# Layer-2 attention: how the per-tile sums are turned in PSUM bank 7, and where the turned sums and the node maxima sit there

A Trainium2 kernel in raw Bass, reviewed for correctness before it was run.

## The reference

~~~python
import numpy as np
import jax
import jax.numpy as jnp
def _softmax(x, axis=-1):
    return jax.nn.softmax(x, axis=axis)
def _gelu(x):
    return jax.nn.gelu(x, approximate=True)
def _silu(x):
    return jax.nn.silu(x)
def _sigmoid(x):
    return jax.nn.sigmoid(x)
def _layernorm(x, axis=-1, eps=1e-05):
    m = jnp.mean(x, axis=axis, keepdims=True)
    v = jnp.var(x, axis=axis, keepdims=True)
    return (x - m) / jnp.sqrt(v + eps)
def _scatter_add(tgt, idx, src, axis=0):
    return tgt.at[idx].add(src)
def _segment_sum(src, seg, n):
    return jax.ops.segment_sum(src, seg, n)
kernel_name = 'mk_gnn_preln_d4_gnn_r32_c9dfab'
def setup_inputs(seed: int=0):
    np.random.seed(seed)
    _w = jnp.asarray
    def _rec_inputs():
        import jax
        import jax.numpy as jnp
        _gk = jax.random.key(seed)
        x = -0.0003713 + 1 * jax.random.normal(jax.random.fold_in(_gk, 1), (3125, 128), jnp.float32)
        _s = jax.random.randint(jax.random.fold_in(_gk, 2), (50000,), 0, 3125, jnp.int32)
        _d = jax.random.randint(jax.random.fold_in(_gk, 3), (50000,), 0, 3125, jnp.int32)
        _loop = jnp.arange(3125, dtype=jnp.int32)
        src = jnp.concatenate([_s, _d, _loop])
        dst = jnp.concatenate([_d, _s, _loop])
        _o = jnp.argsort(dst, stable=True)
        src = src[_o]
        dst = dst[_o]
        edge_attr_64 = jax.random.uniform(jax.random.fold_in(_gk, 12), (103125, 64), jnp.float32, 0.0, 1)
        return (x, src, dst, edge_attr_64)
    x, src, dst, edge_attr_64 = _rec_inputs()
    def _L0_gnn_setup():
        import jax, jax.numpy as jnp
        import numpy as np
        N_NODES = 3125
        N_EDGES = 50000
        F_IN = 128
        H1 = 128
        H2 = 128
        def _gcn_norm(edge_index, num_nodes):
            loop = jnp.arange(num_nodes, dtype=edge_index.dtype)
            row = jnp.concatenate([edge_index[0], loop])
            col = jnp.concatenate([edge_index[1], loop])
            ones = jnp.ones_like(col, dtype=jnp.float32)
            deg = jax.ops.segment_sum(ones, col, num_segments=num_nodes)
            dinv = jnp.where(deg > 0, 1.0 / jnp.sqrt(deg), 0.0)
            norm = dinv[row] * dinv[col]
            return (row, col, norm)
        def _gcn_conv(x, W, b, row, col, norm, num_nodes):
            h = x @ W
            msg = h[row] * norm[:, None]
            out = jax.ops.segment_sum(msg, col, num_segments=num_nodes)
            return out + b
        key = jax.random.key(seed)
        k1, k2, k3, k4 = jax.random.split(key, 4)
        x = jax.random.normal(k1, (N_NODES, F_IN), dtype=jnp.float32)
        edge_index = jax.random.randint(k2, (2, N_EDGES), 0, N_NODES, dtype=jnp.int64)
        W1 = jax.random.normal(k3, (F_IN, H1), dtype=jnp.float32) / np.sqrt(F_IN)
        b1 = jnp.zeros((H1,), dtype=jnp.float32)
        W2 = jax.random.normal(k4, (H1, H2), dtype=jnp.float32) / np.sqrt(H1)
        b2 = jnp.zeros((H2,), dtype=jnp.float32)
        return {'x': x, 'edge_index': edge_index, 'W1': W1, 'b1': b1, 'W2': W2, 'b2': b2}
    _L0_gnn_all = _L0_gnn_setup()
    _L0_gnn_in = {k: v for k, v in _L0_gnn_all.items() if k in ('W1', 'b1', 'W2', 'b2')}
    del _L0_gnn_all
    def _L1_gnn_setup():
        import jax, jax.numpy as jnp
        import numpy as np
        N_NODES = 3125
        N_EDGES = 50000
        IN_CH = 128
        HEADS = 4
        OUT_CH = 32
        key = jax.random.key(seed)
        k1, k2, k3, k4 = jax.random.split(key, 4)
        x = jax.random.normal(k1, (N_NODES, IN_CH), dtype=jnp.float32)
        edge_index = jax.random.randint(k2, (2, N_EDGES), 0, N_NODES, dtype=jnp.int64)
        W = jax.random.normal(k3, (IN_CH, HEADS * OUT_CH), dtype=jnp.float32) * (1.0 / np.sqrt(IN_CH))
        att = jax.random.normal(k4, (HEADS, OUT_CH), dtype=jnp.float32)
        return {'x': x, 'edge_index': edge_index, 'W': W, 'att': att}
    _L1_gnn_all = _L1_gnn_setup()
    _L1_gnn_in = {k: v for k, v in _L1_gnn_all.items() if k in ('W', 'att')}
    del _L1_gnn_all
    def _L2_gnn_setup():
        import jax, jax.numpy as jnp
        import numpy as np
        N, E, D, H = (3125, 50000, 128, 2)
        NEG_SLOPE = 0.2
        EPS = 1e-16
        def _segment_softmax(alpha, seg, num_segments):
            m = jax.ops.segment_max(alpha, seg, num_segments=num_segments)
            a = jnp.exp(alpha - m[seg])
            z = jax.ops.segment_sum(a, seg, num_segments=num_segments)
            return a / (z[seg] + EPS)
        key = jax.random.key(seed)
        ks = jax.random.split(key, 12)
        s = 1.0 / np.sqrt(D)
        return {'x': jax.random.normal(ks[0], (N, D), jnp.float32), 'edge_index': jax.random.randint(ks[1], (2, E), 0, N, jnp.int64), 'gamma': jnp.ones((D,), jnp.float32), 'beta': jnp.zeros((D,), jnp.float32), 'Wl': jax.random.normal(ks[2], (D, H * D), jnp.float32) * s, 'bl': jnp.zeros((H * D,), jnp.float32), 'Wr': jax.random.normal(ks[3], (D, H * D), jnp.float32) * s, 'br': jnp.zeros((H * D,), jnp.float32), 'att': jax.random.normal(ks[4], (H, D), jnp.float32) * s, 'res_W': jax.random.normal(ks[5], (D, D), jnp.float32) * s, 'bias': jnp.zeros((D,), jnp.float32)}
    _L2_gnn_all = _L2_gnn_setup()
    _L2_gnn_in = {k: v for k, v in _L2_gnn_all.items() if k in ('gamma', 'beta', 'Wl', 'bl', 'Wr', 'br', 'att', 'res_W', 'bias')}
    del _L2_gnn_all
    def _L3_gnn_setup():
        import jax, jax.numpy as jnp
        import numpy as np
        N, P, Fdim, K = (3125, 31250, 128, 64)
        NRI, NRA = (3, 2)
        def ssp(x):
            return jax.nn.softplus(x) - jnp.log(2.0)
        def residual(x, W1, b1, W2, b2):
            return x + ssp(ssp(x) @ W1 + b1) @ W2 + b2
        key = jax.random.key(seed)
        ks = jax.random.split(key, 20)
        s = 1.0 / np.sqrt(Fdim)
        inp = {'x': jax.random.normal(ks[0], (N, Fdim), jnp.float32), 'rbf': jax.random.uniform(ks[1], (P, K), jnp.float32), 'idx_i': jax.random.randint(ks[2], (P,), 0, N), 'idx_j': jax.random.randint(ks[3], (P,), 0, N), 'k2f_W': jax.random.normal(ks[4], (K, Fdim), jnp.float32) / np.sqrt(K), 'Wi': jax.random.normal(ks[5], (Fdim, Fdim), jnp.float32) * s, 'bi': jnp.zeros((Fdim,), jnp.float32), 'Wj': jax.random.normal(ks[6], (Fdim, Fdim), jnp.float32) * s, 'bj': jnp.zeros((Fdim,), jnp.float32), 'res_int_W1': jax.random.normal(ks[7], (NRI, Fdim, Fdim), jnp.float32) * s, 'res_int_b1': jnp.zeros((NRI, Fdim), jnp.float32), 'res_int_W2': jax.random.normal(ks[8], (NRI, Fdim, Fdim), jnp.float32) * s, 'res_int_b2': jnp.zeros((NRI, Fdim), jnp.float32), 'dense_W': jax.random.normal(ks[9], (Fdim, Fdim), jnp.float32) * s, 'dense_b': jnp.zeros((Fdim,), jnp.float32), 'u': jnp.ones((Fdim,), jnp.float32), 'res_at_W1': jax.random.normal(ks[10], (NRA, Fdim, Fdim), jnp.float32) * s, 'res_at_b1': jnp.zeros((NRA, Fdim), jnp.float32), 'res_at_W2': jax.random.normal(ks[11], (NRA, Fdim, Fdim), jnp.float32) * s, 'res_at_b2': jnp.zeros((NRA, Fdim), jnp.float32)}
        return inp
    _L3_gnn_all = _L3_gnn_setup()
    _L3_gnn_in = {k: v for k, v in _L3_gnn_all.items() if k in ('k2f_W', 'Wi', 'bi', 'Wj', 'bj', 'res_int_W1', 'res_int_b1', 'res_int_W2', 'res_int_b2', 'dense_W', 'dense_b', 'u', 'res_at_W1', 'res_at_b1', 'res_at_W2', 'res_at_b2')}
    del _L3_gnn_all
    return {'x': x, 'src': src, 'dst': dst, 'edge_attr_64': edge_attr_64, 'L0_gnn_W1': _L0_gnn_in['W1'], 'L0_gnn_b1': _L0_gnn_in['b1'], 'L0_gnn_W2': _L0_gnn_in['W2'], 'L0_gnn_b2': _L0_gnn_in['b2'], 'L1_gnn_W': _L1_gnn_in['W'], 'L1_gnn_att': _L1_gnn_in['att'], 'L2_gnn_gamma': _L2_gnn_in['gamma'], 'L2_gnn_beta': _L2_gnn_in['beta'], 'L2_gnn_Wl': _L2_gnn_in['Wl'], 'L2_gnn_bl': _L2_gnn_in['bl'], 'L2_gnn_Wr': _L2_gnn_in['Wr'], 'L2_gnn_br': _L2_gnn_in['br'], 'L2_gnn_att': _L2_gnn_in['att'], 'L2_gnn_res_W': _L2_gnn_in['res_W'], 'L2_gnn_bias': _L2_gnn_in['bias'], 'L3_gnn_k2f_W': _L3_gnn_in['k2f_W'], 'L3_gnn_Wi': _L3_gnn_in['Wi'], 'L3_gnn_bi': _L3_gnn_in['bi'], 'L3_gnn_Wj': _L3_gnn_in['Wj'], 'L3_gnn_bj': _L3_gnn_in['bj'], 'L3_gnn_res_int_W1': _L3_gnn_in['res_int_W1'], 'L3_gnn_res_int_b1': _L3_gnn_in['res_int_b1'], 'L3_gnn_res_int_W2': _L3_gnn_in['res_int_W2'], 'L3_gnn_res_int_b2': _L3_gnn_in['res_int_b2'], 'L3_gnn_dense_W': _L3_gnn_in['dense_W'], 'L3_gnn_dense_b': _L3_gnn_in['dense_b'], 'L3_gnn_u': _L3_gnn_in['u'], 'L3_gnn_res_at_W1': _L3_gnn_in['res_at_W1'], 'L3_gnn_res_at_b1': _L3_gnn_in['res_at_b1'], 'L3_gnn_res_at_W2': _L3_gnn_in['res_at_W2'], 'L3_gnn_res_at_b2': _L3_gnn_in['res_at_b2']}
def reference(x, src, dst, edge_attr_64, L0_gnn_W1, L0_gnn_b1, L0_gnn_W2, L0_gnn_b2, L1_gnn_W, L1_gnn_att, L2_gnn_gamma, L2_gnn_beta, L2_gnn_Wl, L2_gnn_bl, L2_gnn_Wr, L2_gnn_br, L2_gnn_att, L2_gnn_res_W, L2_gnn_bias, L3_gnn_k2f_W, L3_gnn_Wi, L3_gnn_bi, L3_gnn_Wj, L3_gnn_bj, L3_gnn_res_int_W1, L3_gnn_res_int_b1, L3_gnn_res_int_W2, L3_gnn_res_int_b2, L3_gnn_dense_W, L3_gnn_dense_b, L3_gnn_u, L3_gnn_res_at_W1, L3_gnn_res_at_b1, L3_gnn_res_at_W2, L3_gnn_res_at_b2):
    import jax
    import jax.numpy as jnp
    def _L0_gnn_ref(x, edge_index, W1, b1, W2, b2):
        import jax, jax.numpy as jnp
        import numpy as np
        N_NODES = 3125
        N_EDGES = 50000
        F_IN = 128
        H1 = 128
        H2 = 128
        def _gcn_norm(edge_index, num_nodes):
            loop = jnp.arange(num_nodes, dtype=edge_index.dtype)
            row = jnp.concatenate([edge_index[0], loop])
            col = jnp.concatenate([edge_index[1], loop])
            ones = jnp.ones_like(col, dtype=jnp.float32)
            deg = jax.ops.segment_sum(ones, col, num_segments=num_nodes)
            dinv = jnp.where(deg > 0, 1.0 / jnp.sqrt(deg), 0.0)
            norm = dinv[row] * dinv[col]
            return (row, col, norm)
        def _gcn_conv(x, W, b, row, col, norm, num_nodes):
            h = x @ W
            msg = h[row] * norm[:, None]
            out = jax.ops.segment_sum(msg, col, num_segments=num_nodes)
            return out + b
        N = x.shape[0]
        row, col, norm = _gcn_norm(edge_index, N)
        h = jax.nn.relu(_gcn_conv(x, W1, b1, row, col, norm, N))
        h = _gcn_conv(h, W2, b2, row, col, norm, N)
        return jax.nn.softmax(h, axis=1)
    def _L1_gnn_ref(x, edge_index, W, att):
        import jax, jax.numpy as jnp
        import numpy as np
        N_NODES = 3125
        N_EDGES = 50000
        IN_CH = 128
        HEADS = 4
        OUT_CH = 32
        N = x.shape[0]
        row, col = (edge_index[0], edge_index[1])
        projected = (x @ W).reshape(N, HEADS, OUT_CH)
        src = projected[row]
        dst = projected[col]
        scores = jnp.tanh(src + dst)
        scores = jnp.einsum('ehc,hc->eh', scores, att)
        scores = jnp.exp(scores - jnp.max(scores, axis=0, keepdims=True))
        out = jax.ops.segment_sum(src * scores[:, :, None], col, num_segments=N)
        normalizer = jax.ops.segment_sum(scores, col, num_segments=N)
        out = out / jnp.maximum(normalizer, 1e-12)[:, :, None]
        return out.reshape(N, HEADS * OUT_CH)
    def _L2_gnn_ref(x, edge_index, gamma, beta, Wl, bl, Wr, br, att, res_W, bias):
        import jax, jax.numpy as jnp
        import numpy as np
        N, E, D, H = (3125, 50000, 128, 2)
        NEG_SLOPE = 0.2
        EPS = 1e-16
        def _segment_softmax(alpha, seg, num_segments):
            m = jax.ops.segment_max(alpha, seg, num_segments=num_segments)
            a = jnp.exp(alpha - m[seg])
            z = jax.ops.segment_sum(a, seg, num_segments=num_segments)
            return a / (z[seg] + EPS)
        n = x.shape[0]
        residual = x
        mu = x.mean(-1, keepdims=True)
        var = ((x - mu) ** 2).mean(-1, keepdims=True)
        h = (x - mu) * jax.lax.rsqrt(var + 1e-05) * gamma + beta
        h = jax.nn.relu(h)
        xl = (h @ Wl + bl).reshape(n, H, D)
        xr = (h @ Wr + br).reshape(n, H, D)
        src, dst = (edge_index[0], edge_index[1])
        e = jax.nn.leaky_relu(xl[src] + xr[dst], NEG_SLOPE)
        alpha = jnp.einsum('ehd,hd->eh', e, att)
        alpha = _segment_softmax(alpha, dst, n)
        msg = xl[src] * alpha[..., None]
        out = jax.ops.segment_sum(msg, dst, num_segments=n)
        out = out.mean(axis=1)
        out = out + h @ res_W + bias
        return residual + out
    def _L3_gnn_ref(x, rbf, idx_i, idx_j, k2f_W, Wi, bi, Wj, bj, res_int_W1, res_int_b1, res_int_W2, res_int_b2, dense_W, dense_b, u, res_at_W1, res_at_b1, res_at_W2, res_at_b2):
        import jax, jax.numpy as jnp
        import numpy as np
        N, P, Fdim, K = (3125, 31250, 128, 64)
        NRI, NRA = (3, 2)
        def ssp(x):
            return jax.nn.softplus(x) - jnp.log(2.0)
        def residual(x, W1, b1, W2, b2):
            return x + ssp(ssp(x) @ W1 + b1) @ W2 + b2
        n = x.shape[0]
        xa = ssp(x)
        g = rbf @ k2f_W
        xi = xa @ Wi + bi
        msg = g * (xa @ Wj + bj)[idx_j]
        xj = jax.ops.segment_sum(msg, idx_i, num_segments=n)
        m = xi + xj
        for l in range(NRI):
            m = residual(m, res_int_W1[l], res_int_b1[l], res_int_W2[l], res_int_b2[l])
        m = ssp(m)
        out = u * x + m @ dense_W + dense_b
        for l in range(NRA):
            out = residual(out, res_at_W1[l], res_at_b1[l], res_at_W2[l], res_at_b2[l])
        return out
    edge_index = jnp.stack([src, dst])
    h = jnp.maximum(_layernorm(x, axis=-1), 0.0)
    x = x + _L0_gnn_ref(h, edge_index, L0_gnn_W1, L0_gnn_b1, L0_gnn_W2, L0_gnn_b2)
    h = jnp.maximum(_layernorm(x, axis=-1), 0.0)
    x = x + _L1_gnn_ref(h, edge_index, L1_gnn_W, L1_gnn_att)
    h = jnp.maximum(_layernorm(x, axis=-1), 0.0)
    x = x + _L2_gnn_ref(h, edge_index, L2_gnn_gamma, L2_gnn_beta, L2_gnn_Wl, L2_gnn_bl, L2_gnn_Wr, L2_gnn_br, L2_gnn_att, L2_gnn_res_W, L2_gnn_bias)
    h = jnp.maximum(_layernorm(x, axis=-1), 0.0)
    x = x + _L3_gnn_ref(h, edge_attr_64, src, dst, L3_gnn_k2f_W, L3_gnn_Wi, L3_gnn_bi, L3_gnn_Wj, L3_gnn_bj, L3_gnn_res_int_W1, L3_gnn_res_int_b1, L3_gnn_res_int_W2, L3_gnn_res_int_b2, L3_gnn_dense_W, L3_gnn_dense_b, L3_gnn_u, L3_gnn_res_at_W1, L3_gnn_res_at_b1, L3_gnn_res_at_W2, L3_gnn_res_at_b2)
    return x
_drawn_inputs = setup_inputs
def setup_inputs(seed=0):
    import zlib
    import numpy as np
    out = dict(_drawn_inputs(seed))
    spreads = {'L0_gnn_b1': (0.0, 0.8),
     'L0_gnn_b2': (0.0, 0.8),
     'L2_gnn_gamma': (1.0, 0.2),
     'L2_gnn_beta': (0.0, 0.1),
     'L2_gnn_bl': (0.0, 0.1),
     'L2_gnn_br': (0.0, 0.8),
     'L2_gnn_bias': (0.0, 0.1),
     'L3_gnn_bi': (0.0, 0.487),
     'L3_gnn_bj': (0.0, 0.1),
     'L3_gnn_res_int_b1': (0.0, 0.54),
     'L3_gnn_res_int_b2': (0.0, 0.276),
     'L3_gnn_dense_b': (0.0, 0.416),
     'L3_gnn_u': (1.0, 0.2),
     'L3_gnn_res_at_b1': (0.0, 0.55),
     'L3_gnn_res_at_b2': (0.0, 0.335)}
    factors = {'L0_gnn_W1': 8.0, 'L0_gnn_W2': 8.0, 'L2_gnn_Wr': 7.302}
    for name, (base, spread) in spreads.items():
        noise = np.random.default_rng([zlib.crc32(name.encode()), seed]).standard_normal(out[name].shape)
        drawn = base * np.exp(spread * noise) if base else spread * noise
        out[name] = jnp.asarray(drawn.astype(out[name].dtype))
    for name, factor in factors.items():
        out[name] = (out[name] * factor).astype(out[name].dtype)
    return out
~~~

## The kernel before

This version failed with a data race:

~~~text
PsumBankConflict: PSUM bank conflict (core 0): PE WRITE(bank7) and the earlier PE WRITE(bank7) both use PSUM bank 7, partitions 0-31, and nothing orders them: the earlier instruction is PE instruction #8788 and engine PE is only synchronized with PE instructions through #8776. PSUM collision: two Tensor Engine matmuls from different row tiles (stationary operands at SBUF partitions 0 and 32, tiling mode 32x128) write the same PSUM bank quadrant (partitions 0-127 and 0-127) without ordering. The PE array runs different row tiles of one tiling mode concurrently; on trn2 this is NRT error 1004 (PSUM_COLLISION) at 4 or more fp32 columns per matmul and silently wrong sums at 1-2 columns. Order the two with a semaphore wait, or put them on different banks. (neuron-cc's scheduler fences such pairs, in a pass concourse does not run; Tile serializes the accesses to each PSUM bank.)
Prior Instruction I-17716 :  PE Matmult out=[dt.float32@bank7_set:[[512, 128], [1, 20]]] in=[dt.float32@ident_set:[[128, 20], [1, 20]], dt.float32@tile_rows0_set:[[256, 20], [1, 128]]] start_tensor_calc=True stop_tensor_calc=True is_transpose=True tile_size=(32, 128) tile_position=(0, 0) 
[cut]
~~~

Parts that the change does not touch are left out, as marked.

~~~python
from contextlib import ExitStack
import numpy as np
import concourse.bass as bass
from concourse import mybir
ALU = mybir.AluOpType
ACT = mybir.ActivationFunctionType
AX = mybir.AxisListType
F32 = mybir.dt.float32
I32 = mybir.dt.int32
BF16 = mybir.dt.bfloat16
FP16 = mybir.dt.float16
P = 128
F = 128
WIN = 20
PARTS = 3
WROWS = WIN * PARTS
HROWS = 64
SUB = 4
TILE = P * SUB
RING = 4
DIGIT = 64
COUNT = 2 * SUB
ROUND = 1.5 * 2 ** 23
FAR = 2.0 ** 100
NEAR = 2.0 ** 97
CHUNK = 512
BANKS = 8
GROUP = 24
BATCH = 4
LN_EPS = 1e-5
# ... lines 31 to 59 left out
class Kernel:
# ... lines 61 to 65 left out
    def sb(self, name, shape, dt=F32):
        return self.ctx.enter_context(self.nc.sbuf_tensor(name, shape, dt))
class Heads:
    def __init__(self, k, layer, heads, stride, tiles):
        self.heads, self.stride, self.cells = heads, stride, heads * stride
        self.zs = 1 if layer == 1 else heads
        self.att = [k.sb(f"att_cells{layer}_{h}", [F, self.cells]) for h in range(self.zs)]
# ... lines 73 to 76 left out
class Stage:
# ... lines 78 to 80 left out
    def sem(self, name):
        s = self.ctx.enter_context(self.nc.semaphore(f"{self.name}_{name}"))
# ... lines 83 to 103 left out
def load_everything(k):
    nc, ins = k.nc, k.ins
    B, T, N = k.blocks, k.tiles, k.n_nodes
    k.bank = [k.ctx.enter_context(nc.psum_tensor(f"bank{i}", [P, CHUNK], F32)) for i in range(BANKS)]
# ... lines 108 to 156 left out
    k.always = k.sb("always", [P, 1])
    k.ident = k.sb("ident", [P, P])
    k.ones = k.sb("ones", [P, P])
    k.lower = k.sb("lower", [P, P])
# ... lines 161 to 171 left out
    k.raised = [k.msg[i][:, :, :].rearrange("p j f -> p (j f)") for i in range(2)]
    k.tile_rows = [k.sb(f"tile_rows{i}", [k.soft2.cells, HEADS2 * F]) for i in range(2)]
    k.top_cells = [k.sb(f"top_cells{i}", [k.soft2.cells, WIN]) for i in range(2)]
    k.counts = [a[:, :, :].rearrange("p a n -> p (a n)").bitcast(FP16)[:, 0:GROUP * k.cells].rearrange(
# ... lines 176 to 183 left out
    k.table1 = nc.dram_tensor("table1", [N, F], F32).ap()
    k.table2 = nc.dram_tensor("table2", [N, 2 * F], F32).ap()
    k.parts1 = nc.dram_tensor("parts1", [N, PARTS, F], BF16).ap()
    k.parts2 = nc.dram_tensor("parts2", [N, PARTS, 2 * F], BF16).ap()
    k.isd = nc.dram_tensor("isd", [N], F32).ap()
    k.local_rows = nc.dram_tensor("local_rows", [T, TILE], BF16).ap()
    k.sums = [[nc.dram_tensor(f"sums{i}_{j}", [N + P, F], F32).ap() for j in range(SUB)] for i in range(2)]
    k.all_counts = nc.dram_tensor("counts", [T, P, k.cells], FP16).ap()
# ... lines 192 to 222 left out
    with Stage(k, "setup") as st:
        loaded, made, done, flat = st.sem("loaded"), st.sem("made"), st.sem("done"), st.sem("flat")
        cast = st.sem("cast")
        with st.block() as block:
# ... lines 227 to 234 left out
            def _(pool):
                pool.iota(k.iota_i[:, :], pattern=[[1, k.cells]], base=0, channel_multiplier=0).then_inc(made, 1)
                pool.iota(k.iota_pi[:, :], pattern=[[0, 1]], base=0, channel_multiplier=1).then_inc(made, 1)
                one, two = k.soft1, k.soft2
                pool.memset(k.ident[:, :], 0.0)
                pool.memset(k.ones[:, :], 1.0)
                pool.memset(k.lower[:, :], 1.0)
# ... lines 242 to 254 left out
                pool.wait_ge(flat, 1)
                pool.affine_select(out=k.ident[:, :], in_=k.ident[:, :], compare_op=ALU.not_equal, fill=1.0,
                                   base=0, pattern=[[-1, P]], channel_multiplier=1)
                pool.affine_select(out=k.lower[:, :], in_=k.lower[:, :], compare_op=ALU.is_ge, fill=0.0,
# ... lines 259 to 263 left out
                for a in (one, two):
                    pool.affine_select(out=a.far[:, :].rearrange("p (h n) -> p h n", h=a.heads),
                                       in_=a.far[:, :].rearrange("p (h n) -> p h n", h=a.heads),
                                       compare_op=ALU.not_equal, fill=FAR, base=0,
                                       pattern=[[0, a.heads], [-PARTS, a.stride]], channel_multiplier=1)
                    pool.affine_select(out=a.place[:, :], in_=a.place[:, :], compare_op=ALU.not_equal, fill=1.0,
                                       base=0, pattern=[[-1, WIN]], channel_multiplier=1)
# ... lines 271 to 281 left out
                for a in (one, two):
                    pool.affine_select(out=a.far[:, :], in_=a.far[:, :], compare_op=ALU.not_equal, fill=-FAR,
                                       base=-WROWS, pattern=[[0, a.cells]], channel_multiplier=1)
                    pool.affine_select(out=a.place[:, :], in_=a.place[:, :], compare_op=ALU.not_equal, fill=1.0,
                                       base=-a.stride, pattern=[[-1, WIN]], channel_multiplier=1)
                pool.affine_select(out=one.own[:, :].rearrange("p (h c) -> p h c", h=HEADS1),
                                   in_=one.own[:, :].rearrange("p (h c) -> p h c", h=HEADS1),
# ... lines 289 to 300 left out
            def _(pe):
                pe.wait_ge(loaded, 16 * len(loads))
                pe.wait_ge(made, 3)
                pe.transpose(k.bank[1][:, 0:HEADS2], k.att2_rows[:, :],
                             k.ident[0:HEADS2, 0:HEADS2]).then_inc(done, 1)
            @block.vector
            def _(dve):
# ... lines 308 to 352 left out
def store_local_rows(k):
# ... lines 354 to 356 left out
    with Stage(k, "locals") as st:
        turned, copied, stored = st.sem("turned"), st.sem("copied"), st.sem("stored")
        with st.block() as block:
            @block.tensor
            def _(pe):
                for b in range(blocks):
                    n = min(P, cols - b * P)
                    pe.transpose(k.bank[b][0:n, 0:P], k.local[:, b * P:b * P + n], k.ident[:, :]).then_inc(turned, 1)
            @block.scalar
            def _(act):
# ... lines 367 to 436 left out
def to_feature_major(k, name, src, dst, func=None, scale=1.0, bias=0.0):
    def product(pe, c, bank):
        lo, hi = chunks(k.n_nodes)[c]
        for b in range(lo // P, hi // P):
            mm = pe.transpose(bank[:, b * P - lo:(b + 1) * P - lo], src[:, b, :], k.ident[:, :])
        return mm
    def take(act, c, bank):
# ... lines 444 to 448 left out
def add_to_nodes(k, name, src, dst):
    def product(pe, c, bank):
        lo, hi = chunks(k.n_nodes)[c]
        for b in range(lo // P, hi // P):
            mm = pe.transpose(bank[:, b * P - lo:(b + 1) * P - lo], src[:, b * P:(b + 1) * P], k.ident[:, :])
        return mm
    def take(dve, c, bank):
# ... lines 456 to 486 left out
def store_parts(k, name, rows, rest, parts, table):
    width = rows.shape[1] // k.blocks
    groups = [(b, min(b + 5, k.blocks)) for b in range(0, k.blocks, 5)]
    G = len(groups)
# ... lines 491 to 522 left out
def layer_norm(k, name, src, dst, relu):
    B = k.blocks
# ... lines 525 to 951 left out
                    def copy_rows(t):
                        act.wait_ge(rows_ready, t.t + 1)
                        wait_count(act, msg_ready, t.t - 1)
                        act.copy(k.zact[t.two][:, 0, :], k.bank[2 + t.two][:, :]).then_inc(copied, 1)
                    def copy_out(t):
                        act.wait_ge(joined, t.t + 1)
                        for j in range(SUB):
                            wait_count(act, scattered[t.two][j], (half_rounds(t) - 1) * 16)
                        act.copy(out_rows(t).rearrange("p j f -> p (j f)"),
                                 k.bank[4 + t.two][:, :]).then_inc(out_ready, 1)
                    over_tiles(act, k.tiles, [(2, copy_out), (0, copy_rows)])
                @block.vector
                def _(dve):
                    def onehots(t):
                        wait_count(dve, rows_ready, t.t - 1)
                        dve.wait_ge(dst_loaded[t.slot], (t.rounds + 1) * 16)
                        make_onehot_t(k, dve, t).then_inc(onehot_t_ready, 1)
                    def messages(t):
                        mine = k.src_f[:, bass.ds(t.t * SUB, SUB)]
                        row = k.src_row[t.two][:, :].rearrange("p (j e) -> p j e", e=P)
                        wait_count(dve, joined, t.t - 1)
                        dve.wait_ge(src_loaded[t.two], (half_rounds(t) + 1) * 16)
                        dve.tensor_tensor(same(t), row, mine.unsqueeze(2).to_broadcast([P, SUB, P]),
                                          ALU.is_equal).then_inc(same_ready, 1)
                        dve.wait_ge(same_ready, t.t + 1)
                        wait_count(dve, row_picked, t.t)
                        dve.tensor_tensor(k.earlier[:, :, :], same(t), k.lower[:, :].unsqueeze(1).to_broadcast(
                            [P, SUB, P]), ALU.mult).then_inc(row_picked_in, 1)
                        dve.wait_ge(copied, t.t + 1)
                        dve.wait_ge(filter_ready, t.t + 1)
                        dve.tensor_tensor(k.msg[t.two][:, :, :],
                                          k.zact[t.two][:, 0, :].rearrange("p (j f) -> p j f", f=F),
                                          k.bank[t.two][:, :].rearrange("p (j f) -> p j f", f=F),
                                          ALU.mult).then_inc(msg_ready, 1)
                        dve.wait_ge(row_picked_in, t.t + 1)
                        dve.tensor_reduce(k.picked[:, 0:SUB], k.earlier[:, :, :], AX.X, ALU.add).then_inc(
                            before_ready, 1)
                        dve.tensor_scalar(k.picked[:, SUB:2 * SUB], mine, -1.0, k.spare[:, 0:1],
                                          ALU.mult, ALU.add).then_inc(away_ready, 1)
                        dve.wait_ge(away_ready, t.t + 1)
                        dve.scalar_tensor_tensor(out=k.picked[:, 2 * SUB:3 * SUB], in0=k.picked[:, 0:SUB], scalar=0.5,
                                                 in1=k.picked[:, SUB:2 * SUB], op0=ALU.is_gt,
                                                 op1=ALU.mult).then_inc(row_picked, 1)
                        dve.wait_ge(row_picked, t.t + 1)
                        for j in range(SUB):
                            wait_count(dve, scattered[t.two][j], (half_rounds(t) - 1) * 16)
                        dve.tensor_tensor(k.idx[t.slot][:, :], k.picked[:, 2 * SUB:3 * SUB], mine,
                                          ALU.add).then_inc(row_ready, 1)
                    row_picked_in, away_ready = st.sem("earlier_ready"), st.sem("away_ready")
                    over_tiles(dve, k.tiles, [(0, onehots), (1, messages)])
                @block.gpsimd
                def _(pool):
                    def scatter(t):
                        pool.wait_ge(out_ready, t.t + 1)
                        pool.wait_ge(row_ready, t.t + 1)
                        for j in range(SUB):
                            wait_count(pool, scattered[t.two][j], half_rounds(t) * 16)
                        pool.sem_inc(begun, 1)
                        for j in range(SUB):
                            pool.indirect_dma_start(
                                out=k.sums[t.two][j], out_offset=bass.IndirectOffsetOnAxis(
                                    ap=k.idx[t.slot][:, j:j + 1], axis=0),
                                in_=out_rows(t)[:, j, :], in_offset=None,
                                compute_op=ALU.add).then_inc(scattered[t.two][j], 16)
                    over_tiles(pool, k.tiles, [(1, scatter)])
                    for two in range(2):
                        for j in range(SUB):
                            pool.wait_ge(scattered[two][j], 16 * ceil_div(k.tiles - two, 2))
    repeated(k, one_pass, rows=True)
def attend(k, name, a, table, table_dst):
    gat = a.zs > 1
    width = F * a.zs
    cells, heads, stride = a.cells, a.heads, a.stride
    def z_bank(t, h):
        return k.bank[h * 2 + t.two]
    def score_bank(t):
        return k.bank[4 if gat else 2 + t.two][0:cells, :]
    def weight_bank(t):
        return k.bank[5 if gat else 4 + t.two][:, 0:SUB * cells]
    def sum_bank(t):
        return k.bank[6][0:cells, 0:width] if gat else k.bank[6 + t.two][:, 0:WIN]
    def turned_bank(t):
        return k.bank[7][:, 0:heads * WIN]
    def top_bank(t):
        return k.bank[7][0:heads, 64:64 + WIN]
    def weights(t):
        return k.edge_rows[t.two][:, 0:SUB * cells].rearrange("p (j c) -> p j c", c=cells)
    def raised(t):
        return k.raised[t.two][0:cells, :]
    with Stage(k, name) as st:
        idx_loaded, gathers_begun, rows_loaded = gather_sems(st)
        loads_begun, scores_begun, turns_begun = st.sem("loads_begun"), st.sem("scores_begun"), st.sem("turns_begun")
        dst_loaded = [st.sem(f"dst_loaded{i}") for i in range(RING)]
        win_loaded = [st.sem(f"win_loaded{i}") for i in range(RING)]
        onehot_t_ready, z_ready, slope_ready, act_ready = (st.sem("onehot_t_ready"), st.sem("z_ready"),
                                                           st.sem("slope_ready"), st.sem("act_ready"))
        score_ready, top_found, top_ready = st.sem("score_ready"), st.sem("top_found"), st.sem("top_ready")
        raised_ready, turned, weight_ready = st.sem("raised_ready"), st.sem("turned"), st.sem("weight_ready")
        sums_ready, kept = st.sem("sums_ready"), st.sem("kept")
        copied, sums_turned = st.sem("copied"), st.sem("sums_turned")
        cells_ready, top_turned, top_kept, best = (st.sem("cells_ready"), st.sem("top_turned"),
                                                   st.sem("top_kept"), st.sem("best"))
        with st.block() as block:
            @block.sync
            def _(sp):
                def indices(t):
                    load_indices(k, sp, idx_loaded, rows_loaded, t)
                def loads(t):
                    at = window_base(k, sp, t)
                    wait_count(sp, z_ready, t.t + 1 - RING)
                    sp.sem_inc(loads_begun, 1)
                    load_window(k, sp, table_dst, at, dst_loaded, win_loaded, t)
                over_tiles(sp, k.tiles, [(0, indices), (0, loads)], head=2)
            @block.gpsimd
            def _(pool):
                def rows(t):
                    wait_count(pool, sums_ready, t.t + 1 - RING)
                    gather(k, pool, table, width, idx_loaded, gathers_begun, rows_loaded, t)
                over_tiles(pool, k.tiles, [(0, rows)], head=2)
            @block.tensor
            def _(pe):
                def features(t):
                    pe.wait_ge(win_loaded[t.slot], (t.rounds + 1) * 16)
                    pe.wait_ge(onehot_t_ready, t.t + 1)
                    wait_count(pe, act_ready, t.t - 1)
                    g = gathered(k, t.slot, width)
                    for j in range(SUB):
                        pe.wait_ge(rows_loaded[t.slot][j], (t.rounds + 1) * 16)
                        for h in range(a.zs):
                            pe.matmul(z_bank(t, h)[:, j * P:(j + 1) * P], g[:, j, h * F:(h + 1) * F],
                                      k.ident[:, :], is_transpose=True, start=(j == 0), stop=False,
                                      skip_group_check=True)
                    for h in range(a.zs):
                        mm = pe.matmul(z_bank(t, h)[:, :], k.window[t.slot][0:WROWS, h * F:(h + 1) * F],
                                       k.onehot_t[t.two][0:WROWS, :], start=False, stop=True,
                                       skip_group_check=True)
                    mm.then_inc(z_ready, 1)
                def scores(t):
                    wait_count(pe, raised_ready, t.t if gat else t.t - 1)
                    pe.sem_inc(scores_begun, 1)
                    pe.matmul(score_bank(t), a.far[:, :], k.onehot_t[t.two][:, :], start=True, stop=False)
                    pe.wait_ge(act_ready, t.t + 1)
                    for h in range(a.zs):
                        mm = pe.matmul(score_bank(t), a.att[h][:, :], k.zact[t.two][:, h, :], start=False,
                                       stop=(h == a.zs - 1))
                    mm.then_inc(score_ready, 1)
                def turn(t):
                    pe.wait_ge(raised_ready, t.t + 1)
                    wait_count(pe, weight_ready, t.t if gat else t.t - 1)
                    pe.sem_inc(turns_begun, 1)
                    for j in range(SUB):
                        mm = pe.transpose(weight_bank(t)[:, j * cells:(j + 1) * cells],
                                          raised(t)[:, j * P:(j + 1) * P], k.ident[0:cells, 0:cells])
                    mm.then_inc(turned, 1)
                def turn_top(t):
                    pe.wait_ge(cells_ready, t.t + 1)
                    wait_count(pe, best, t.t)
                    wait_count(pe, top_kept, t.t)
                    wait_count(pe, kept, t.t - 1)
                    pe.sem_inc(turns_begun, 1)
                    pe.matmul(top_bank(t), a.own[:, :], k.top_cells[t.two][:, :], start=True,
                              stop=True).then_inc(top_turned, 1)
                def sums(t):
                    pe.wait_ge(weight_ready, t.t + 1)
                    wait_count(pe, copied if gat else kept, t.t if gat else t.t - 1)
                    g = gathered(k, t.slot, width)
                    if gat:
                        for j in range(SUB):
                            mm = pe.matmul(sum_bank(t), weights(t)[:, j, :], g[:, j, :], start=(j == 0),
                                           stop=(j == SUB - 1))
                    else:
                        c = F // heads
                        for h in range(heads):
                            for j in range(SUB):
                                mm = pe.matmul(sum_bank(t)[h * c:(h + 1) * c, :], g[:, j, h * c:(h + 1) * c],
                                               weights(t)[:, j, h * stride:h * stride + WIN], start=(j == 0),
                                               stop=(j == SUB - 1))
                    mm.then_inc(sums_ready, 1)
                def turn_sums(t):
                    pe.wait_ge(copied, t.t + 1)
                    wait_count(pe, kept, t.t)
                    pe.sem_inc(turns_begun, 1)
                    for h in range(heads):
                        lo = h * stride
                        mm = pe.transpose(turned_bank(t)[:, h * WIN:(h + 1) * WIN],
                                          k.tile_rows[t.two][lo:lo + WIN, h * F:(h + 1) * F],
                                          k.ident[lo:lo + WIN, lo:lo + WIN])
                    mm.then_inc(sums_turned, 1)
                if gat:
                    over_tiles(pe, k.tiles, [(3, turn_top), (4, turn_sums), (3, sums), (2, turn), (1, scores),
                                             (0, features)], head=2)
                else:
                    over_tiles(pe, k.tiles, [(3, sums), (2, turn), (1, scores), (0, features)], head=2)
            @block.scalar
            def _(act):
                def activate(t):
                    act.wait_ge(z_ready, t.t + 1)
                    wait_count(act, score_ready, t.t - 1)
                    if gat:
                        for h in range(a.zs):
                            m = act.mul(k.zact[t.two][:, h, :], z_bank(t, h)[:, :], 0.2)
                        m.then_inc(slope_ready, 1)
                    else:
                        act.activation(k.zact[t.two][:, 0, :], z_bank(t, 0)[:, :], ACT.Tanh).then_inc(act_ready, 1)
                def raise_scores(t):
                    act.wait_ge(top_ready, t.t + 1)
                    wait_count(act, turned, t.t - 1)
                    act.activation(raised(t), score_bank(t), ACT.Exp, bias=k.neg_top[0:cells, bass.ds(t.t, 1)],
                                   accum_out=k.weight_sum[0:cells, bass.ds(t.t, 1)]).then_inc(raised_ready, 1)
                def copy_sums(t):
                    act.wait_ge(sums_ready, t.t + 1)
                    wait_count(act, sums_turned, t.t - 1)
                    act.copy(k.tile_rows[t.two][:, :], sum_bank(t)).then_inc(copied, 1)
                def keep_sums(t):
                    act.wait_ge(sums_ready, t.t + 1)
                    act.copy(a.partial[:, 0, bass.ds(t.t, 1), :].rearrange("p t n -> p (t n)"),
                             sum_bank(t)).then_inc(kept, 1)
                if gat:
                    over_tiles(act, k.tiles, [(3, copy_sums), (1, raise_scores), (0, activate)], head=2)
                else:
                    over_tiles(act, k.tiles, [(3, keep_sums), (1, raise_scores), (0, activate)], head=2)
            @block.vector
            def _(dve):
                def onehots(t):
                    wait_count(dve, score_ready, t.t - 1)
                    dve.wait_ge(dst_loaded[t.slot], (t.rounds + 1) * 16)
                    make_onehot_t(k, dve, t).then_inc(onehot_t_ready, 1)
                def leaky(t):
                    dve.wait_ge(slope_ready, t.t + 1)
                    for h in range(a.zs):
                        za = k.zact[t.two][:, h, :]
                        m = dve.tensor_tensor(za, za, z_bank(t, h)[:, :], ALU.max)
                    m.then_inc(act_ready, 1)
                def tops(t):
                    dve.wait_ge(score_ready, t.t + 1)
                    raw = k.neg_raw[0:cells, t.two:t.two + 1]
                    dve.tensor_reduce(raw, score_bank(t), AX.X, ALU.max, negate=True).then_inc(top_found, 1)
                    dve.wait_ge(top_found, t.t + 1)
                    dve.tensor_scalar(k.neg_top[0:cells, bass.ds(t.t, 1)], raw, NEAR, None,
                                      ALU.min).then_inc(top_ready, 1)
                    if gat:
                        wait_count(dve, top_turned, t.t - 1)
                        dve.wait_ge(top_ready, t.t + 1)
                        dve.tensor_scalar(k.top_cells[t.two][:, :], a.place[:, :],
                                          k.neg_top[0:cells, bass.ds(t.t, 1)], -1.0, ALU.mult,
                                          ALU.mult).then_inc(cells_ready, 1)
                def edge_weights(t):
                    dve.wait_ge(turned, t.t + 1)
                    wait_count(dve, sums_ready, t.t - 1)
                    dve.tensor_copy(k.edge_rows[t.two][:, 0:SUB * cells], weight_bank(t)).then_inc(weight_ready, 1)
                def best_of_nodes(t):
                    at = window_base(k, dve, t)
                    dve.wait_ge(top_turned, t.t + 1)
                    wait_count(dve, sums_turned, t.t)
                    dve.tensor_copy(k.rows[0:heads, bass.ds(t.t * WIN, WIN)], top_bank(t)).then_inc(top_kept, 1)
                    wait_count(dve, best, t.t)
                    m = k.node_top[:, bass.ds(at, WIN)]
                    dve.tensor_tensor(m, m, top_bank(t), ALU.max).then_inc(best, 1)
                def keep_sums(t):
                    dve.wait_ge(sums_turned, t.t + 1)
                    dve.tensor_copy(a.partial[:, :, bass.ds(t.t, 1), :].rearrange("p z t n -> p z (t n)"),
                                    turned_bank(t).rearrange("p (z n) -> p z n", n=WIN)).then_inc(kept, 1)
                if gat:
                    over_tiles(dve, k.tiles, [(4, keep_sums), (3, best_of_nodes), (2, edge_weights), (1, tops),
                                              (0, onehots), (0, leaky)], head=2)
                else:
                    over_tiles(dve, k.tiles, [(2, edge_weights), (1, tops), (0, onehots)], head=2)
def scale_columns(k, dve, a, out, columns, g):
    n = g.size
    return dve.tensor_tensor(out[0:a.cells, 0:n * WIN].rearrange("p (t n) -> p t n", n=WIN),
                             columns[0:a.cells, bass.ds(g.t, n)].unsqueeze(2).to_broadcast([a.cells, n, WIN]),
                             a.place[:, :].unsqueeze(1).to_broadcast([a.cells, n, WIN]), ALU.mult)
def tiles_of(flat, g):
    return flat[:, bass.ds(g.t * WIN, g.size * WIN)]
def add_rows(k, eng, added, total, rows, g):
    for lo in range(0, g.size, BATCH):
        n = min(BATCH, g.size - lo)
        for i, at in enumerate(window_bases(k, eng, g.t + lo, n)):
            wait_count(eng, added, g.t + lo + i)
            z = total[:, bass.ds(at, WIN)]
            eng.tensor_tensor(z, z, rows[:, (lo + i) * WIN:(lo + i + 1) * WIN], ALU.add).then_inc(added, 1)
def merge_additive(k):
    a, heads, cells = k.soft1, HEADS1, k.soft1.cells
    flat = k.partial[:, 0:k.tiles * WIN]
    with Stage(k, "addm") as st:
        step, turned, spread, raised = st.sem("step"), st.sem("turned"), st.sem("spread"), st.sem("raised")
        factors_ready, sums_ready, rows_ready = st.sem("factors_ready"), st.sem("sums_ready"), st.sem("rows_ready")
        spread_ready, scaled, rows_kept = st.sem("spread_ready"), st.sem("scaled"), st.sem("rows_kept")
        adds_begun = st.sem("adds_begun")
        added, rows_added, rescaled = st.sem("added"), st.sem("rows_added"), st.sem("rescaled")
        new, change = k.best[0:1, 0:heads], k.best[0:1, heads:2 * heads]
        def factors(g):
            return k.raised[g.par]
        def row_sums(g):
            return k.zact[g.par][:, 0, :]
        def kept_rows(g):
            return k.zact[g.par][0:heads, 1, :]
        with st.block() as block:
            @block.vector
            def _(dve):
                dve.tensor_reduce(k.small[0:cells, 0:1], k.neg_top[0:cells, :], AX.X, ALU.min).then_inc(step, 1)
                dve.wait_ge(turned, 1)
                dve.tensor_reduce(new, k.bank[0][0:1, 0:cells].rearrange("p (h n) -> p h n", h=heads), AX.X,
                                  ALU.min).then_inc(step, 1)
                dve.wait_ge(step, 2)
                dve.tensor_tensor(new, new, k.running[:, :], ALU.min).then_inc(step, 1)
                dve.wait_ge(step, 3)
                dve.tensor_tensor(change, new, k.running[:, :], ALU.subtract).then_inc(step, 1)
                dve.wait_ge(step, 4)
                dve.tensor_copy(k.running[:, :], new)
                dve.wait_ge(spread, 1)
                dve.tensor_tensor(k.small[0:cells, 4:4 + heads], k.bank[1][0:cells, 0:heads],
                                  a.own[:, :].rearrange("p (h c) -> p h c", h=heads)[:, :, 0], ALU.mult)
                dve.tensor_tensor(k.small[:, 8:8 + heads], k.bank[1][:, heads:2 * heads], k.head_mask[:, :], ALU.mult)
                dve.tensor_tensor(k.small[0:heads, 12:12 + heads], k.bank[1][0:heads, heads:2 * heads],
                                  k.ident[0:heads, 0:heads], ALU.mult).then_inc(step, 1)
                dve.wait_ge(step, 5)
                dve.tensor_reduce(k.small[0:cells, 0:1], k.small[0:cells, 4:4 + heads], AX.X, ALU.add)
                dve.tensor_reduce(k.small[:, 1:2], k.small[:, 8:8 + heads], AX.X, ALU.add)
                dve.tensor_reduce(k.small[0:heads, 2:3], k.small[0:heads, 12:12 + heads], AX.X,
                                  ALU.add).then_inc(step, 1)
                dve.wait_ge(raised, 1)
                dve.tensor_tensor(k.weight_sum[0:cells, :], k.weight_sum[0:cells, :], k.factor[0:cells, :], ALU.mult)
                dve.tensor_scalar(k.acc[:, 0, :], k.acc[:, 0, :], k.small[:, 1:2], None, ALU.mult)
                dve.tensor_scalar(k.node_sum1[:, :], k.node_sum1[:, :], k.small[0:heads, 2:3], None,
                                  ALU.mult).then_inc(rescaled, 1)
                dve.wait_ge(rescaled, 1)
                def spread_and_add(now, past):
                    if now is not None:
                        wait_count(dve, spread_ready, now.g - 1)
                        scale_columns(k, dve, a, factors(now), k.factor, now).then_inc(factors_ready, 1)
                        scale_columns(k, dve, a, row_sums(now), k.weight_sum, now).then_inc(sums_ready, 1)
                    if past is not None:
                        dve.wait_ge(spread_ready, past.g + 1)
                        p = tiles_of(flat, past)
                        dve.tensor_tensor(p, p, k.bank[2 + past.par][:, 0:past.size * WIN], ALU.mult).then_inc(scaled, 1)
                        dve.wait_ge(scaled, past.g + 1)
                        dve.sem_inc(adds_begun, 1)
                        for lo in range(0, past.size, BATCH):
                            n = min(BATCH, past.size - lo)
                            for i, at in enumerate(window_bases(k, dve, past.t + lo, n)):
                                wait_count(dve, added, past.t + lo + i)
                                w = k.acc[:, 0, bass.ds(at, WIN)]
                                dve.tensor_tensor(w, w, flat[:, bass.ds((past.t + lo + i) * WIN, WIN)],
# ... lines 1296 to 1298 left out
            def _(pe):
                pe.wait_ge(step, 1)
                pe.transpose(k.bank[0][0:1, 0:cells], k.small[0:cells, 0:1], k.ident[0:cells, 0:cells]).then_inc(turned, 1)
                pe.wait_ge(step, 4)
                pe.matmul(k.bank[1][:, 0:2 * heads], k.ones[0:1, :], k.best[0:1, :], start=True,
# ... lines 1304 to 1429 left out
def divide_additive(k):
    B, heads, c = k.blocks, HEADS1, F // HEADS1
    cs = chunks(k.n_nodes)
    with Stage(k, "div1") as st:
        sums_turned, step, ready, taken = st.sem("sums_turned"), st.sem("step"), st.sem("ready"), st.sem("taken")
        with st.block() as block:
            @block.tensor
            def _(pe):
                for b in range(B):
                    mm = pe.transpose(k.bank[7][:, b * heads:(b + 1) * heads], k.node_sum1[:, b * P:(b + 1) * P],
                                      k.ident[0:heads, 0:heads])
                mm.then_inc(sums_turned, 1)
                for i, (lo, hi) in enumerate(cs):
                    for b in range(lo // P, hi // P):
                        mm = pe.transpose(k.bank[i][:, b * P - lo:(b + 1) * P - lo], k.acc[:, 0, b * P:(b + 1) * P],
                                          k.ident[:, :])
                    mm.then_inc(ready, 1)
            @block.vector
# ... lines 1448 to 1465 left out
def divide_gat(k):
# ... lines 1467 to 1469 left out
    with Stage(k, "div2") as st:
        sums_turned, step, ready = st.sem("sums_turned"), st.sem("step"), st.sem("ready")
        taken, summed = st.sem("taken"), st.sem("summed")
        with st.block() as block:
            @block.tensor
            def _(pe):
                for b in range(B):
                    mm = pe.transpose(k.bank[7][:, b * heads:(b + 1) * heads], k.node_sum[:, b * P:(b + 1) * P],
                                      k.ident[0:heads, 0:heads])
                mm.then_inc(sums_turned, 1)
                for i, (lo, hi) in enumerate(cs):
                    wait_count(pe, taken, i - 1)
                    for n, src in enumerate(srcs):
                        for b in range(lo // P, hi // P):
                            mm = pe.transpose(k.bank[n * 2 + i % 2][:, b * P - lo:(b + 1) * P - lo],
                                              src[:, b * P:(b + 1) * P], k.ident[:, :])
                    mm.then_inc(ready, 1)
            @block.vector
# ... lines 1488 to 1563 left out
def turn_to_nodes(k, name, src, dst):
    def product(pe, c, bank):
        lo, hi = chunks(k.n_nodes)[c]
        for b in range(lo // P, hi // P):
            mm = pe.transpose(bank[:, b * P - lo:(b + 1) * P - lo], src[:, b * P:(b + 1) * P], k.ident[:, :])
        return mm
    def take(act, c, bank):
# ... lines 1571 to 1684 left out
def collect_sums(k):
# ... lines 1686 to 1708 left out
    def product(pe, c, bank):
        lo, hi = chunks(k.n_nodes)[c]
        for b in range(lo // P, hi // P):
            mm = pe.transpose(bank[:, b * P - lo:(b + 1) * P - lo], total[:, b, :], k.ident[:, :])
        return mm
    def take(dve, c, bank):
# ... lines 1715 to 1767 left out
def kernel(**inputs):
# ... lines 1769 to 1793 left out
    ins = {name: nc.dram_tensor(f"in_{name}", a.shape, _mybir.dt.from_np(a.dtype), kind="ExternalInput").ap()
           for name, a in arrays.items()}
    out = nc.dram_tensor("out_nodes", (n, f), _mybir.dt.from_np(x.dtype), kind="ExternalOutput").ap()
# ... lines 1797 to 1800 left out
~~~

## The change

The change removes the conflict between the two per-head transposes, whose operands started at SBUF partitions 0 and 32 and so used different row tiles on one bank. Each head now transposes all `cells` rows of its half of `tile_rows`, starting at partition 0, so both transposes use the same row tile. `keep_sums` then picks the useful `WIN` columns of each head with a strided view. `top_bank` moves to column 256 to stay clear of the wider result.

~~~diff
--- before.py
+++ after.py
@@ -1030,11 +1030,11 @@
         return k.bank[5 if gat else 4 + t.two][:, 0:SUB * cells]
     def sum_bank(t):
         return k.bank[6][0:cells, 0:width] if gat else k.bank[6 + t.two][:, 0:WIN]
     def turned_bank(t):
-        return k.bank[7][:, 0:heads * WIN]
+        return k.bank[7][:, 0:heads * cells]
     def top_bank(t):
-        return k.bank[7][0:heads, 64:64 + WIN]
+        return k.bank[7][0:heads, 256:256 + WIN]
     def weights(t):
         return k.edge_rows[t.two][:, 0:SUB * cells].rearrange("p (j c) -> p j c", c=cells)
     def raised(t):
         return k.raised[t.two][0:cells, :]
@@ -1131,12 +1131,10 @@
                     pe.wait_ge(copied, t.t + 1)
                     wait_count(pe, kept, t.t)
                     pe.sem_inc(turns_begun, 1)
                     for h in range(heads):
-                        lo = h * stride
-                        mm = pe.transpose(turned_bank(t)[:, h * WIN:(h + 1) * WIN],
-                                          k.tile_rows[t.two][lo:lo + WIN, h * F:(h + 1) * F],
-                                          k.ident[lo:lo + WIN, lo:lo + WIN])
+                        mm = pe.transpose(turned_bank(t)[:, h * cells:(h + 1) * cells],
+                                          k.tile_rows[t.two][:, h * F:(h + 1) * F], k.ident[0:cells, 0:cells])
                     mm.then_inc(sums_turned, 1)
                 if gat:
                     over_tiles(pe, k.tiles, [(3, turn_top), (4, turn_sums), (3, sums), (2, turn), (1, scores),
                                              (0, features)], head=2)
@@ -1209,9 +1207,10 @@
                     dve.tensor_tensor(m, m, top_bank(t), ALU.max).then_inc(best, 1)
                 def keep_sums(t):
                     dve.wait_ge(sums_turned, t.t + 1)
                     dve.tensor_copy(a.partial[:, :, bass.ds(t.t, 1), :].rearrange("p z t n -> p z (t n)"),
-                                    turned_bank(t).rearrange("p (z n) -> p z n", n=WIN)).then_inc(kept, 1)
+                                    k.bank[7][:, 0:heads * (cells + stride)].rearrange(
+                                        "p (z c) -> p z c", z=heads)[:, :, 0:WIN]).then_inc(kept, 1)
                 if gat:
                     over_tiles(dve, k.tiles, [(4, keep_sums), (3, best_of_nodes), (2, edge_weights), (1, tops),
                                               (0, onehots), (0, leaky)], head=2)
                 else:
~~~

## The check

The check is the build for the chip, then a run in the instruction-level simulator with its race detector on. The run must end, and the outputs must be finite and agree with the reference within bounds. The ways it can end:

A. it passes
B. a data race: two accesses to the same memory (SBUF, PSUM or DRAM) that nothing orders, a PSUM bank conflict among them
C. a semaphore race: a wait that different increments can meet, or an increment or clear that is not ordered with a wait and can change what the wait sees
D. deadlock or hang: instructions wait on each other for ever, whether the build finds the cycle, the simulator stops, or the run times out
E. NaN or inf turns up in an output or on the way
F. wrong values: finite, but they differ from the reference by more than the check allows
G. a read of memory that was never written or still holds another tile's data, or an access out of bounds
H. the build refuses the kernel: no space, an operand or instruction that the hardware rules do not allow, or a check of the builder such as low-precision accumulation
I. the chip stops the program with an error

## The review, before the run

The earlier error puts the second head at partition 32, so in layer 2 `stride` = 32, `cells` = 64, `heads` = 2 and `width` = 256.

**Layout: safe.**
- Head 0 is turned into columns 0–63 and head 1 into 64–127. The wanted rows are 0–19 and 32–51, so the wanted columns are 0–19 and 64+32 = 96–115.
- The view `0:heads * (cells + stride)` is 192 columns, split into two rows of 96. With `[:, :, 0:WIN]` it reads 0–19 and 96–115, all written.
- Columns 128–191 lie in the view but are not read. `top_bank` at 256–275 is disjoint and inside the 512-column bank.

**Uninitialised rows: safe.** `copy_sums` fills all of `tile_rows` [64, 256] from `sum_bank`, and the sums matmul writes all 64 rows. Padding cells score about -2^100, except rows 21 and 53, which score 0. `neg_top` is capped at 2^97, so `Exp` gives 0 in the rows at -2^100 and a finite value in rows 21 and 53, and no NaN enters through rows 20–31 or 52–63.

**PE against PE on bank 7: safe.** Both transposes start at partition 0 with 64 rows. `turn_top` also contracts 64 rows from partition 0. The reported row-tile pair is gone.

**has_written: safe.** Every write to bank 7 is a complete group, and the start flag clears bits but not data. `top_bank` therefore survives a transpose into other columns.

**Other buffers: safe.**
- Score bank 4 is guarded by `raised_ready`, weight bank 5 by `weight_ready`, sum bank 6 by `copied`, and the z banks by `act_ready`.
- `tile_rows` reuse waits for `sums_turned` ≥ t-1, and `top_cells` reuse for `top_turned` ≥ t-1.
- Each wait in step s is met by work of the same or an earlier step, so no cycle was found.

**Bank 7 between PE and DVE: least trusted.** The Trainium skill's PSUM page says engines must be kept apart per bank and 32-partition quadrant, not per address. Moving `top_bank` to other columns therefore orders nothing. It sits on partitions 0–1, and the transposes write partitions 0–127 of the same bank.

In step s PE runs `turn_top(s-3)` and then `turn_sums(s-4)`. DVE runs `keep_sums(s-4)` and then `best_of_nodes(s-3)`.

- `turn_top(T)` against earlier reads: `wait_count(pe, best, t.t)` covers `best_of_nodes(T-1)`, and `wait_count(pe, kept, t.t - 1)` covers `keep_sums(T-2)`. Ordered.
- `best_of_nodes(T)` after `turn_sums(T-1)`: `wait_count(dve, sums_turned, t.t)`. Ordered.
- `turn_sums(T)` after `best_of_nodes(T)`: `turn_sums` has no wait on `best` or `top_kept`. It borrows the wait of `turn_top(T+1)`, issued just before it, which requires `best` ≥ T+1.

The borrowed wait disappears for the last tile L. In step L+4 there is no `turn_top(L+1)`. `turn_sums(L)` then waits only for `copied` ≥ L+1 and `kept` ≥ L.

- The L-th `kept` increment comes from `keep_sums(L-1)`. In DVE order of step L+3, that runs before `best_of_nodes(L)`.
- `copied` comes from ACT after `sums_ready`. That chain reaches DVE only through `edge_weights(L)`, in step L+2.

Neither wait covers the two DVE reads of `top_bank(L)`, the `tensor_copy` and the `ALU.max`. In the other direction, `best_of_nodes(L)` waits for `sums_turned` ≥ L, which is only `turn_sums(L-1)`.

So the last transposes and the last maxima reads share bank 7, partitions 0–31, with no ordering. The DVE reads probably finish first in time. However, the earlier message compares what each engine is synchronised through, so luck in timing does not help. The previous run stopped at the first tile's transposes and never reached this tail. The cure is `wait_count(pe, best, t.t + 1)` in `turn_sums`.

The remaining doubt is the hidden `over_tiles`, which could arrange its tail differently, and the unseen layer-2 merge code that no run has reached.

Chances: A 0.15, B 0.71, C 0.03, D 0.02, E 0.02, F 0.04, G 0.01, H 0.01, I 0.01.

Forecast: B.

## The result

The version failed with a data race.

~~~text
PsumBankConflict: PSUM bank conflict (core 0): PE WRITE(bank7) and the earlier DVE READ(bank7) both use PSUM bank 7, partitions 0-31, and nothing orders them: the earlier instruction is DVE instruction #5570 and engine PE is only synchronized with DVE instructions through #5568. Two engines may not access one 2048-byte PSUM bank within the same 32-partition quadrant at the same time, reads included and whether or not their bytes overlap (here partitions 0-1 on DVE and 0-127 on PE): the bank is one single-ported RAM per partition and the hardware does not arbitrate. On trn2 the NEFF runs to completion and NRT reports TRAINIUM_NC_ERROR_TYPE_PSUM_COLLISION (NRT_EXEC_COMPLETED_WITH_ERR, code 1004), a colliding read can return corrupted data and a colliding Activation or DVE write is mostly dropped; measured for every pairing of a PE write, an Activation read or write and a DVE read or write in one block, clean across quadrants and across banks. Order the two with a semaphore wait, or put them on different banks. (neuron-cc's scheduler fences such pairs, in a pass concourse does not run; Tile serializes the accesses to each PSUM bank.)
Prior Instruction I-19069 : DVE TensorTensor out=[dt.float32@fm_ab_set:R[DVE_tmp_19072][[6400, 2], [1, 20]]] in=[dt.float32@fm_ab_set:R[DVE_tmp_19072][[6400, 2], [1, 20]], dt.float32@bank7_set+256:[[512, 2], [1, 20]]] op=AluOpType.max  update:S[gat_best]++1
Current Instruction I-18286 :  PE Matmult out=[dt.float32@bank7_set:[[512, 128], [1, 64]]] in=[dt.float32@ident_set:[[128, 64], [1, 64]], dt.float32@tile_rows1_set:[[256, 64], [1, 128]]] start_tensor_calc=True stop_tensor_calc=True is_transpose=True tile_size=(64, 128) tile_position=(0, 0) 
~~~

## The repair

A later version passed the same check. Against the failing version:

~~~diff
--- before.py
+++ after.py
@@ -1124,18 +1124,19 @@
                         for h in range(heads):
                             for j in range(SUB):
                                 mm = pe.matmul(sum_bank(t)[h * c:(h + 1) * c, :], g[:, j, h * c:(h + 1) * c],
                                                weights(t)[:, j, h * stride:h * stride + WIN], start=(j == 0),
                                                stop=(j == SUB - 1))
                     mm.then_inc(sums_ready, 1)
                 def turn_sums(t):
                     pe.wait_ge(copied, t.t + 1)
                     wait_count(pe, kept, t.t)
+                    pe.wait_ge(best, t.t + 1)
                     pe.sem_inc(turns_begun, 1)
                     for h in range(heads):
                         mm = pe.transpose(turned_bank(t)[:, h * cells:(h + 1) * cells],
                                           k.tile_rows[t.two][:, h * F:(h + 1) * F], k.ident[0:cells, 0:cells])
                     mm.then_inc(sums_turned, 1)
                 if gat:
                     over_tiles(pe, k.tiles, [(3, turn_top), (4, turn_sums), (3, sums), (2, turn), (1, scores),
                                              (0, features)], head=2)
                 else:
~~~

## Why

**The fault.** In `attend`, bank 7 serves two purposes in the layer with `gat` set. `turn_top` writes `top_bank` on partitions 0–1, and `best_of_nodes` reads it on DVE. `turn_sums` writes `turned_bank` on partitions 0–127, and `keep_sums` reads it on DVE. The two uses share bank 7 and the quadrant of partitions 0–31. The change moved `top_bank` to columns 256–275, which separates bytes and not the bank.

`turn_sums` waits only for `pe.wait_ge(copied, t.t + 1)` and `wait_count(pe, kept, t.t)`. Neither covers the reads made by `best_of_nodes` for the same tile. Both lines are unchanged from the version before, so the gap is older than this change.

**Why most tiles are ordered.** The PE list is `(3, turn_top), (4, turn_sums)`. With stages run in list order, step T+4 holds `turn_top(T+1)` and then `turn_sums(T)`. `turn_top(T+1)` contains `wait_count(pe, best, t.t)`, which demands `best` ≥ T+1. PE therefore already knows that `best_of_nodes(T)` is done.

**Why the last tile is not.** For the last tile L there is no `turn_top(L+1)`.
- `kept` ≥ L is met by `keep_sums(L-1)`. In DVE list order of step L+3 it runs just before `best_of_nodes(L)`.
- `copied` ≥ L+1 leads back through `sums_ready` and `weight_ready` to `edge_weights(L)`, in step L+2. That is earlier still.

So PE's knowledge of DVE ends at `keep_sums(L-1)`. `best_of_nodes(L)` then issues a `tensor_copy` and the `ALU.max`.

The tool says PE is synchronised with DVE "only" through #5568 and that the earlier read is #5570, `op=AluOpType.max` with `update:S[gat_best]++1`. If the numbering skips waits and register work, #5568 is that `keep_sums`, #5569 the `tensor_copy` and #5570 the max. The current instruction is a transpose of 64 rows with its output at the start of bank 7, so it is head 0 of `turn_sums`.

**The repair.** The single added line is `pe.wait_ge(best, t.t + 1)` in `turn_sums`. The `best` increment hangs on the `ALU.max` itself, the last `top_bank` read of tile t. The `tensor_copy` precedes it in the same DVE queue. Every later bank 7 write by `turn_sums` now follows both.

This is a cure: it adds the missing dependency on the tile's own reader. For tiles before the last it repeats what `turn_top(T+1)` already guaranteed.

It makes no cycle. `best_of_nodes(T)` needs `top_turned` ≥ T+1 and `sums_turned` ≥ T, which come from `turn_top(T)` and `turn_sums(T-1)` in step T+3. `turn_sums(T)` comes in step T+4. The repaired version passed the whole check, so the new layout and its strided read in `keep_sums` needed no further change.

**Not settled.** The body of `over_tiles` and the tile count are not printed, so the message does not itself name the last tile. It does name `tile_rows1`. If `t.two` is the tile's parity, that is an odd tile, so tile 0 had already gone through. This fits the tail and speaks against a fault in every trip. The numbers also do not prove which instruction #5568 is.

## On a chip

The ordering is missing on a chip too. If the two accesses overlapped there, the Trainium skill's PSUM page says the bank is not arbitrated, the run ends with status 1004 and the colliding read can return wrong data, here one tile's node maxima. Whether the DVE read and the transposes would overlap in time on hardware is not shown.

## The review in hindsight

The forecast was right, in both letter and place. The deciding step was refusing to let a neighbouring stage's wait count as the stage's own: "The borrowed wait disappears for the last tile L." It then followed `kept` and `copied` back to their DVE producers and found that both end before `best_of_nodes(L)`. The cure it proposed, `wait_count(pe, best, t.t + 1)`, asks for the same count as the line in the repair.

It also kept apart what the diff changed from what mattered: "Moving `top_bank` to other columns therefore orders nothing."

One statement was given without its ground. "The previous run stopped at the first tile's transposes" cannot be read from the earlier message alone, which shows `tile_rows0` and no tile number. It follows from the old code: every tile issued the same pair of transposes with no wait between them, so the first tile is where the detector would stop. The tail argument also rests on `over_tiles` running its stages in list order, and the review named the hidden `over_tiles` as part of its remaining doubt.

## What to carry to other kernels

In a software pipeline, a stage that relies on a wait made by another stage of a later tile loses that wait when the pipeline drains. Check each stage's own waits with the last tile's numbers, following every semaphore back to the instruction that raises it. When two values share a PSUM bank and quadrant, moving one to other columns does not order a write against the other's reads. Check that the writer waits for the last reader on each engine that reads the bank, and that each reader is ordered against the other value's writes.
